# A change to a kernel

A Trainium2 kernel in raw Bass. Each change is traced through the code before it is run; then its result is given, and at the end why.

## The inputs

From the reference program:

~~~python
kernel_name = 'mk_gnn_resnorm_d2_gnn_r8_48f0ff'
~~~

The reference program's inputs, by name, type and shape:

~~~text
x: float32 [6250, 128]
src: int32 [206250]
dst: int32 [206250]
edge_attr_64: float32 [206250, 64]
L0_gnn_W_pre: float32 [320, 128]
L0_gnn_b_pre: float32 [128]
L0_gnn_W_post1: float32 [1664, 128]
L0_gnn_b_post1: float32 [128]
L0_gnn_W_post2: float32 [128, 128]
L0_gnn_b_post2: float32 [128]
L1_gnn_gcn_w: float32 [128, 128]
L1_gnn_gcn_b: float32 [128]
L1_gnn_gat_w: float32 [128, 256]
L1_gnn_att_src: float32 [2, 128]
L1_gnn_att_dst: float32 [2, 128]
L1_gnn_gat_b: float32 [128]
L1_gnn_ln_gamma: float32 [128]
L1_gnn_ln_beta: float32 [128]
~~~

## The kernel

This version passes the check below. Parts that the changes do not touch are left out, as marked.

~~~python
from contextlib import ExitStack
import concourse.bass as bass
from concourse import mybir
F32 = mybir.dt.float32
BF16 = mybir.dt.bfloat16
I32 = mybir.dt.int32
ALU = mybir.AluOpType
ACT = mybir.ActivationFunctionType
ds = bass.ds
N = 6250
E = 206250
NP = 6400
NB = NP // 128
CH = 512
NCH = (E + CH - 1) // CH
# ... lines 16 to 22 stand in the diff
EPS = 1e-5
GROUPS = [(g * 512, min(512, NP - g * 512)) for g in range((NP + 511) // 512)]
class Entry:
    def __init__(self, i, o):
        self.i, self.o = i, o
    def at(self, n=0):
        return self.i + (self.o + n)
    def slot(self, m):
        return self.o % m
    def uses(self, m, n=0):
        return (self.i + (self.o + m * (1 + n))) // m
    def first(self, m):
        return isinstance(self.i, int) and self.i + self.o < m
def pipeline(eng, T, U, D, stages):
    for i in range(D):
        for lag, f in stages:
            if i >= lag:
                f(Entry(i // U * U, i % U - lag))
    with eng.bass.Fori(D, T, U, engines=bass.OrderedEngineSet([eng.engine])) as i:
        for k in range(U):
            for lag, f in stages:
                f(Entry(i, k - lag))
    for k in range(D):
        for lag, f in stages:
            if k < lag:
                f(Entry(T, k - lag))
class Chain:
    def __init__(self, eng, sem):
        self.eng, self.sem, self.n = eng, sem, 0
# ... lines 52 to 54 left out
    def sync(self):
        self.eng.wait_ge(self.sem, self.n)
# ... lines 57 to 59 left out
def build(nc, d, out, upto=99):
    with ExitStack() as top:
        def sem(name):
            return top.enter_context(nc.semaphore(name))
        def sbt(stack, name, shape, dt=F32):
            return stack.enter_context(nc.sbuf_tensor(name, shape, dt))
        def pst(stack, name, shape, dt=F32):
            return stack.enter_context(nc.psum_tensor(name, shape, dt))
# ... lines 68 to 72 left out
        TBI = dram("TBI", [2 * TMAX], I32)
        TBF = dram("TBF", [TMAX], F32)
        X1D = dram("X1D", [NP, 128])
        XS = dram("XS", [NP, 128])
        TAB = dram("TAB", [NP, 130])
        ADT = dram("ADT", [NP, 2])
        DQ = dram("DQ", [3, NP])
# ... lines 80 to 86 stand in the diff
        ones = sbt(top, "ones", [128, 128])
        dinv = sbt(top, "dinv", [128, NB])
        onesb = sbt(top, "onesb", [128, 128], BF16)
        s_pool = sem("s_pool")
        s_sync = sem("s_sync")
        s_pad = sem("s_pad")
        with ExitStack() as ph:
            xT = acc[:, 0, :]
# ... lines 95 to 97 left out
            dn = sbt(ph, "dn", [128, COLS], I32)
            dp = sbt(ph, "dp", [128, COLS], I32)
            mk = sbt(ph, "mk", [128, COLS], BF16)
            mk2 = sbt(ph, "mk2", [128, COLS], BF16)
            rows = sbt(ph, "rows", [1, 8, NCH + 1])
# ... lines 103 to 113 stand in the diff
            p_idx = sem("p_idx")
            p_row = sem("p_row")
            p_c = sem("p_c")
            p_mm = sem("p_mm")
# ... lines 118 to 123 stand in the diff
            p_rw = sem("p_rw")
            p_msk = sem("p_msk")
            p_tab = sem("p_tab")
            p_fin = sem("p_fin")
            blk = ph.enter_context(nc.Block())
            @blk.sync
            def _(e):
                e.dma_start(wsd[:, 0, :], d["wpre"][0:128, :]).then_inc(p_in, 16)
                e.dma_start(wsd[:, 1, :], d["wpre"][128:256, :]).then_inc(p_in, 16)
                for k in range(2):
                    c = slice(k * NP // 2, (k + 1) * NP // 2)
                    e.dma_start(xT[:, c], d["xT"][:, c]).then_inc(p_x[k], 16)
                    if k == 0:
                        e.wait_ge(p_c, 9)
                        e.dma_start(bpre[0:1, :], d["bpre"].rearrange("(a n) -> a n", a=1)).then_inc(p_in, 16)
                for g in range(NB // 5):
                    e.wait_ge(p_ev, 5 * (g + 1))
                    for t, o in ((Atab, 0), (Btab, 128)):
                        e.dma_start(t[g * 640:(g + 1) * 640, :].rearrange("(b p) f -> p b f", p=128),
                                    stg[:, g % 2, :, o:o + 128]).then_inc(p_out[g % 2], 16)
                e.wait_ge(p_out[0], 16 * 2 * 5)
                e.wait_ge(p_out[1], 16 * 2 * 5)
            @blk.gpsimd
            def _(e):
                e.memset(ident[:, :], 0.0).then_inc(p_c, 1)
                e.wait_ge(p_c, 1)
                e.affine_select(out=ident[:, :], in_=ident[:, :], compare_op=ALU.not_equal, fill=1.0,
                                base=0, pattern=[[-1, 128]], channel_multiplier=1).then_inc(p_c, 1)
                e.memset(ones[:, :], 1.0).then_inc(p_c, 1)
                e.memset(onesb[:, :], 1.0).then_inc(p_c, 1)
                e.iota(iotaW[:, :], pattern=[[1, W]], base=0, channel_multiplier=0,
                       allow_small_or_imprecise_dtypes=True).then_inc(p_c, 1)
                e.iota(cols[:, 5:6], pattern=[[0, 1]], base=0, channel_multiplier=1,
# ... lines 157 to 165 stand in the diff
                e.dma_start(MM[1, :].rearrange("(p t) -> p t", p=128), mk2[:, :]).then_inc(p_fin, 16)
                e.wait_ge(p_tab, 2)
                e.dma_start(TBI.rearrange("(k j p) -> p k j", k=2, p=128), tabi[:, :, :], allow_slow_non_contiguous=True).then_inc(p_fin, 16)
                e.dma_start(TBF.rearrange("(j p) -> p j", p=128), tabf[:, 1, :], allow_slow_non_contiguous=True).then_inc(p_fin, 16)
                e.wait_ge(p_fin, 64)
                e.dma_start(tb[0:1, 0:2 * TMAX], TBI.rearrange("(a n) -> a n", a=1)).then_inc(p_fin, 16)
                e.dma_start(baseF[:, 0:TMAX], TBF.partition_broadcast(128)).then_inc(p_fin, 16)
                e.wait_ge(p_fin, 96)
            @blk.tensor
            def _(e):
                e.wait_ge(p_in, 48)
                e.wait_ge(p_c, 3)
                for b in range(NB):
                    e.wait_ge(p_x[2 * b // NB], 16)
                    if b >= 4:
                        e.wait_ge(p_ev, b - 3)
                    t = pw[b % 4]
                    xb = xT[:, b * 128:(b + 1) * 128]
                    e.matmul(t[:, 0:128], xb, wsd[:, 0, :], start=True, stop=True)
                    e.matmul(t[:, 128:256], xb, wsd[:, 1, :], start=True, stop=False)
                    e.matmul(t[:, 128:256], ones[:, :], bpre[:, :], start=False, stop=True).then_inc(p_mm, 1)
                    if b == 0:
                        e.wait_ge(p_rw, 1)
# ... lines 189 to 194 stand in the diff
                    e.dma_start(rowi[0:1, k, 0:NCH],
                                d["lin"][1:1 + EP].rearrange("(a c b) -> a c b", a=1, b=CH)[:, :, k * (CH - 1)],
                                allow_slow_non_contiguous=True).then_inc(p_row, 16)
                e.dma_start(dn[:, :], d["lin"][1:1 + EP].rearrange("(p t) -> p t", p=128)).then_inc(p_idx, 16)
                e.dma_start(dp[:, :], d["lin"][0:EP].rearrange("(p t) -> p t", p=128)).then_inc(p_idx, 16)
                for b in range(NB):
                    g = b // 5
                    e.wait_ge(p_mm, b + 1)
                    if b % 5 == 0 and g >= 2:
                        e.wait_ge(p_out[g % 2], 32 * (g // 2))
                    e.copy(stg[:, g % 2, b % 5, :], pw[b % 4][:, 0:256]).then_inc(p_ev, 1)
            @blk.vector
            def _(e):
# ... lines 208 to 224 left out
                for k, m in ((0, 2), (1, 3)):
                    o = rowi[0:1, 0, k:k + 1]
                    ch(e.tensor_scalar(o, rows[0:1, 5, NCH - 1:NCH], float(2 ** m - 1), None, ALU.add))
                    ch.sync()
                    ch(e.tensor_scalar(o, o, m, m, ALU.arith_shift_right, ALU.arith_shift_left))
                    ch.sync()
                    ch(e.tensor_scalar(tb[0:1, TK + k:TK + k + 1], o, float(-TLESS), None, ALU.add))
# ... lines 232 to 234 left out
                e.wait_ge(p_c, 8)
                ch(e.tensor_scalar(cols[:, 4:5], cols[:, 5:6], float(W), float(-W), ALU.is_ge, ALU.mult))
                ch.sync()
                ch(e.tensor_tensor(nid[:, :], cols[:, 5:6], cols[:, 4:5], ALU.add))
# ... lines 239 to 245 stand in the diff
                    ch(e.tensor_reduce(cols[:, 0:1], tmp[:, 0, :], mybir.AxisListType.X, ALU.add))
                    ch.sync()
                    ch(e.tensor_scalar(tabf[:, 0, j:j + 1], cols[:, 0:1], -1.0, None, ALU.add))
                    ch.sync()
                    ch(e.tensor_scalar(tmp[:, 0, :], iotaC[:, :], tabf[:, 0, j:j + 1], None, ALU.is_equal))
                    ch.sync()
                    for k in range(2):
                        ch(e.tensor_tensor(tmp[:, 1, :], tmp[:, 0, :], ob[:, k, :], ALU.mult))
                        ch.sync()
                        ch(e.tensor_reduce(cols[:, 1 + k:2 + k], tmp[:, 1, :], mybir.AxisListType.X, ALU.add))
# ... lines 256 to 258 left out
                    ch(e.tensor_scalar(cols[:, 4:5], cols[:, 3:4], float(W), cols[:, 2:3], ALU.mult, ALU.add))
                    ch.sync()
                    ch(e.tensor_scalar(tabf[:, 1, j:j + 1], cols[:, 4:5], float(N), None, ALU.min))
# ... lines 262 to 267 stand in the diff
                ch.sync()
                e.tensor_scalar(mk2[:, :], mk2[:, :], BIG, None, ALU.mult).then_inc(p_msk, 1)
                for b in range(0, NB, 10):
                    e.wait_ge(p_mm, b + 10)
                    ch(e.memset(acc[:, 0, b * 128:(b + 10) * 128], 0.0))
                ch.sync()
                e.wait_ge(p_z, 1)
        if upto < 1:
            return
        phase_l0(nc, d, locals())
        if upto < 2:
            return
        phase_n1(nc, d, locals())
# ... lines 281 to 289 stand in the diff
        phase_n3(nc, d, locals(), out)
def wait(e, s, v):
    if not isinstance(v, int) or v > 0:
        e.wait_ge(s, v)
# ... lines 294 to 296 left out
def kept(e, regs, j):
    return e.snap(regs[j.slot(len(regs))], min_val=0, max_val=N)
def wait_sync(e, s, v, pad):
    e.wait_ge(s, v)
# ... lines 301 to 306 stand in the diff
    return e.value_load(tb[0:1, ds(j.at() + TMAX, 1)], min_val=0, max_val=N)
def phase_l0(nc, d, v):
    sem, sbt, pst = v["sem"], v["sbt"], v["pst"]
    acc, baseF, tb = v["acc"], v["baseF"], v["tb"]
    ident, iotaW, nid, onesb = v["ident"], v["iotaW"], v["nid"], v["onesb"]
    Atab, Btab, MM = v["Atab"], v["Btab"], v["MM"]
    with ExitStack() as ph:
        meta = sbt(ph, "meta", [128, 4, 12], I32)
        ZR = sbt(ph, "ZR", [128, 4, CH])
        WB = sbt(ph, "WB", [128, 4, 128])
        dstb = sbt(ph, "dstb", [128, 4, CH], I32)
        mm2 = sbt(ph, "mm2", [128, 4, 2, CH], BF16)
        G = sbt(ph, "G", [128, 4, 4, 128])
        EE = sbt(ph, "EE", [128, 2, 2, CH])
        oh = sbt(ph, "oh", [128, 4, 4, W])
# ... lines 322 to 324 left out
        iob = sbt(ph, "iob", [128, 2, W])
        ST = sbt(ph, "ST", [128, 2, 2, CH])
        BS = sbt(ph, "BS", [128, 2, 2, CH])
        Z = [pst(ph, f"Z{k}", [128, CH]) for k in range(2)]
        ET = [pst(ph, f"ET{k}", [128, CH]) for k in range(2)]
        S1 = pst(ph, "S1", [128, 512])
        S2 = pst(ph, "S2", [128, 512])
        BK = [pst(ph, f"BK{k}", [128, CH]) for k in range(2)]
# ... lines 333 to 335 left out
        l_mt = [sem(f"l_mt{k}") for k in range(4)]
# ... lines 337 to 339 left out
        l_g = [sem(f"l_g{k}") for k in range(4)]
        s_iob = sem("l_iob")
# ... lines 342 to 357 left out
        s_pool = v["s_pool"]
        s_pad = v["s_pad"]
        s_sync = v["s_sync"]
        blk = ph.enter_context(nc.Block())
        U, D = 4, 8
        @blk.sync
        def _(e):
            for k in range(4):
                e.dma_start(WB[0:64, k, :], d["wpre"][256:320, :]).then_inc(l_we, 16)
            T = load_T(e, tb, 0)
            def loads(j):
# ... lines 369 to 373 left out
                before = 64 * j.uses(4, -1), j.at(-3)
                if not j.first(4):
                    wait_sync(e, l_g[k], before[0], s_sync)
                    wait_sync(e, s_d1, before[1], s_sync)
                e.dma_start(meta[:, k, :], src[0]).then_inc(l_mt[k], 16)
                if not j.first(4):
                    wait_sync(e, s_p1, before[1], s_sync)
# ... lines 381 to 385 left out
        def _(e):
            T = load_T(e, tb, 0)
            def gather(j):
                k = j.slot(4)
                wait(e, l_mt[k], 16 * j.uses(4))
                if not j.first(4):
                    wait(e, s_d2, j.at(-3))
                e.sem_inc(s_pool, 1)
                for s in range(4):
                    e.indirect_dma_start(G[:, k, s, :], None, Atab,
                                         bass.IndirectOffsetOnAxis(ap=meta[:, k, s:s + 1], axis=0)).then_inc(l_g[k], 16)
            pipeline(e, T, U, D, [(0, gather)])
        @blk.vector
        def _(e):
            e.memset(ST[:, :, :, :], 0.0).then_inc(s_i, 1)
            e.wait_ge(s_i, 1)
            T = load_T(e, tb, 0)
            def d1(j):
                k, q = j.slot(4), j.slot(2)
                e.tensor_scalar(iob[:, q, :], iotaW[:, :], baseF[:, ds(j.at(), 1)], None, ALU.add).then_inc(s_iob, 1)
                wait(e, l_db[k], 16 * j.uses(4))
                if not j.first(4):
                    wait(e, s_p1, j.at(-3))
                e.tensor_scalar(ZR[64:128, k, :], dstb[64:128, k, :], baseF[64:128, ds(j.at(), 1)], nid[64:128, 0:1],
                                ALU.subtract, ALU.is_equal).then_inc(s_zr, 1)
                wait(e, l_mt[k], 16 * j.uses(4))
# ... lines 412 to 416 left out
                wait(e, s_iob, j.at(1))
                e.tensor_tensor(oh[:, k, :, :], iob[:, q:q + 1, :].to_broadcast([128, 4, W]),
                                meta[:, k, 4:8].unsqueeze(2).to_broadcast([128, 4, W]),
                                ALU.is_equal).then_inc(s_d1, 1)
            def d2(j):
                wait(e, s_p1, j.at(1))
                wait(e, l_g[j.slot(4)], 64 * j.uses(4))
                if not j.first(2):
                    wait(e, s_p2, j.at(-1))
                e.tensor_tensor(EE[:, j.slot(2), 1, :], Z[j.slot(2)][:, :],
                                G[:, j.slot(4), :, :].rearrange("p s f -> p (s f)"), ALU.add).then_inc(s_d2, 1)
# ... lines 428 to 434 left out
            def d3(j):
                k, q = j.slot(4), j.slot(2)
                wait(e, s_p2t, j.at(1))
                wait(e, l_m[k], 16 * j.uses(4))
# ... lines 439 to 447 left out
            def d4(j, S, n, lo, s_in, s_out, b):
# ... lines 449 to 452 left out
                e.tensor_tensor(a, a, S, ALU.add).then_inc(s_out, 1)
# ... lines 454 to 459 left out
        def _(e):
            T = load_T(e, tb, 0)
# ... lines 462 to 471 left out
            def masks(j):
                c = chunk_of(e, tb, j)
                k = j.slot(4)
                if not j.first(4):
                    wait(e, s_d3, j.at(-3))
                    e.sem_inc(s_pad, 1)
                e.dma_start(mm2[:, k, :, :], MM[:, ds(c * CH, CH)].partition_broadcast(128)).then_inc(l_m[k], 16)
# ... lines 479 to 487 left out
        def _(e):
            e.wait_ge(l_we, 64)
            T = load_T(e, tb, 0)
            def p1(j):
                q, k = j.slot(2), j.slot(4)
                wait(e, s_zr, j.at(1))
                wait(e, l_in[k], 32 * j.uses(4))
                if not j.first(2):
                    wait(e, s_d2, j.at(-1))
                for s in range(4):
                    mm = e.matmul(Z[q][:, s * 128:(s + 1) * 128], ZR[:, k, s * 128:(s + 1) * 128], WB[:, k, :],
                                  start=True, stop=True)
                mm.then_inc(s_p1, 1)
            def p2(j):
# ... lines 502 to 505 left out
                for s in range(4):
                    mm = e.transpose(ET[q][:, s * 128:(s + 1) * 128], EE[:, q, 0, s * 128:(s + 1) * 128], ident[:, :])
                mm.then_inc(s_p2t, 1)
                if not j.first(1):
                    wait(e, s_d4a, j.at())
                for a in range(3):
                    for s in range(4):
                        lhs = EE[:, q, a, s * 128:(s + 1) * 128] if a < 2 else onesb[:, :]
                        rhs = oh[:, k, s, :] if a < 2 else ohb[:, q, s, :]
                        mm = e.matmul(S1[:, a * W:(a + 1) * W], lhs, rhs, start=(s == 0), stop=(s == 3))
                mm.then_inc(s_p2, 1)
            def p3(j):
# ... lines 518 to 521 left out
                for a in range(2):
                    for s in range(4):
                        mm = e.transpose(BK[a][:, s * 128:(s + 1) * 128], ST[:, q, a, s * 128:(s + 1) * 128], ident[:, :])
                mm.then_inc(s_p3, 1)
            def p4(j):
# ... lines 527 to 531 left out
                for a in range(2):
                    for s in range(4):
                        mm = e.matmul(S2[:, a * W:(a + 1) * W], BS[:, q, a, s * 128:(s + 1) * 128], ohl[:, k, s, :],
# ... lines 535 to 542 stand in the diff
def recycle(nc, used):
    with nc.Block() as blk:
        @blk.gpsimd
        def _(e):
            for s in used:
                e.sem_clear(s)
    for s in used:
        nc.release_semaphore(s)
def phase_n1(nc, d, v):
    sbt, pst = v["sbt"], v["pst"]
    used = []
    def sem(name):
        used.append(nc.alloc_semaphore(name=name))
        return used[-1]
    acc, ident, ones, dinv = v["acc"], v["ident"], v["ones"], v["dinv"]
    X1D, XS, DQ, DEG = v["X1D"], v["XS"], v["DQ"], v["DEG"]
    NG = len(GROUPS)
    with ExitStack() as ph:
# ... lines 561 to 581 left out
        TR = [pst(ph, f"TR{k}", [128, 512]) for k in range(2)]
        XT = pst(ph, "XT", [128, 512])
# ... lines 584 to 611 left out
        blk = ph.enter_context(nc.Block())
        def cols(g):
            o, n = GROUPS[g]
            return slice(o, o + n), n, n // 128
        @blk.sync
        def _(e):
            e.dma_start(DEG.rearrange("(a n) -> a n", a=1), acc[0:1, 2, :]).then_inc(s_dg, 16)
# ... lines 619 to 624 left out
            def load(g):
                c, n, _ = cols(g)
                if g >= 3:
                    e.wait_ge(s_h, g - 2)
                e.dma_start(xt[:, g % 3, 0:n], d["xT"][:, c]).then_inc(n_x[g % 3], 16)
                if g >= 3:
                    e.wait_ge(s_d, g - 2)
                if g == 0:
                    e.wait_ge(s_nm, 1)
                    e.dma_start(DQ.rearrange("q (b n) -> b q n", n=128), nm[:, 0:3, :]).then_inc(n_dq, 16)
                    e.wait_ge(n_dq, 16)
                e.dma_start(dq[:, g % 3, :, 0:n], DQ[:, c].partition_broadcast(128)).then_inc(n_q[g % 3], 16)
            def store(g):
                c, n, nb = cols(g)
                e.wait_ge(s_f2, g + 1)
                for t, s in ((X1D, x1), (XS, xs)):
                    e.dma_start(t[c, :].rearrange("(b p) f -> p b f", p=128), s[:, g % 2, 0:nb, :])\
                     .then_inc(n_o[g % 2], 16)
            steps(NG, [(0, load), (5, store)])
            for k in range(2):
                e.wait_ge(n_o[k], 32 * len(range(k, NG, 2)))
        @blk.vector
        def _(e):
# ... lines 648 to 713 left out
            def f1(g):
# ... lines 715 to 725 left out
            def f2(g):
# ... lines 727 to 744 left out
        def _(e):
# ... lines 746 to 769 left out
            def k(g):
                c, n, _ = cols(g)
                e.wait_ge(s_s, g + 1)
                e.copy(acc[:, 0, c], XT[:, 0:n]).then_inc(s_k, 1)
            steps(NG, [(2, h), (4, rs), (6, k), (0, roots)])
        @blk.tensor
        def _(e):
            e.wait_ge(s_dv, 1)
            e.transpose(DG[:, 0:NB], nm[:, 3, :], ident[0:NB, 0:NB]).then_inc(s_tq, 1)
# ... lines 779 to 785 left out
            def r(g):
# ... lines 787 to 791 left out
                for b in range(nb):
                    mm = e.transpose(TR[q][:, b * 128:(b + 1) * 128], rr[:, q, b * 128:(b + 1) * 128], ident[:, :])
                mm.then_inc(s_r, 1)
            def s(g):
# ... lines 796 to 799 left out
                for b in range(nb):
                    mm = e.transpose(XT[:, b * 128:(b + 1) * 128], xs[:, g % 2, b, :], ident[:, :])
                mm.then_inc(s_s, 1)
            def b(g):
# ... lines 804 to 812 left out
                for p, t in ((1, P1[q]), (2, PP[2]), (0, PP[0])):
# ... lines 814 to 817 left out
                    for k in range(4):
                        mm = e.matmul(t[:, 0:n], w1[:, 1 + 4 * p + k, :], agg[k],
                                      start=(p > 0 and k == 0), stop=(k == 3))
                mm.then_inc(s_b, 1)
            steps(NG, [(3, y), (4, r), (6, s), (1, b)])
# ... lines 823 to 910 stand in the diff
        gb = sbt(ph, "gb", [128, 3, 128])
        vv = sbt(ph, "vv", [128, 3, 2])
        tt = sbt(ph, "tt", [128, 2, 4, 128])
        zz = sbt(ph, "zz", [128, 2, 4, 128])
        ts = sbt(ph, "ts", [128, 4, 4, 130])
        adt = sbt(ph, "adt", [128, 4, 4, 2])
        bn = sbt(ph, "bn2", [128, 4, 6])
        mv = sbt(ph, "mv2", [128, 2, 4, 2])
        rs = sbt(ph, "rs2", [128, 2, 4])
        lr = sbt(ph, "lr", [1, 2, 512])
        Q = [pst(ph, f"Q{k}", [128, 512]) for k in range(2)]
# ... lines 922 to 928 stand in the diff
        s_vv = sem("m_vv")
        s_q = sem("m_q")
# ... lines 931 to 938 left out
        s_g = sem("m_g")
        s_v = sem("m_v")
        blk = ph.enter_context(nc.Block())
# ... lines 942 to 947 stand in the diff
            e.dma_start(gwT[:, :, :], d["gatwT"].rearrange("(h c) f -> c h f", h=2)).then_inc(w, 16)
            e.dma_start(at[:, 0, :], d["atts"]).then_inc(w, 16)
# ... lines 950 to 955 stand in the diff
                e.wait_ge(s_g, g + 1)
                e.dma_start(TAB[c, :].rearrange("(b p) f -> p b f", p=128), ts[:, q, 0:nb, :]).then_inc(s_o[q], 16)
                e.dma_start(ADT[c, :].rearrange("(b p) f -> p b f", p=128), adt[:, q, 0:nb, :]).then_inc(s_o[q], 16)
            steps(NG, [(0, store)])
            for k in range(4):
                e.wait_ge(s_o[k], 32 * len(range(k, NG, 4)))
        @blk.tensor
        def _(e):
            e.wait_ge(w, 112)
            for h in range(2):
# ... lines 966 to 973 stand in the diff
                    mm = e.matmul(Q[g % 2][:, b * 128:(b + 1) * 128], acc[:, 0, c.start + b * 128:c.start + (b + 1) * 128],
                                  gw[:, :], start=True, stop=True)
                mm.then_inc(s_q, 1)
            def t(g):
# ... lines 978 to 981 left out
                for b in range(nb):
                    mm = e.transpose(HT[:, b * 128:(b + 1) * 128], ts[:, g % 4, b, 0:128], ident[:, :])
                mm.then_inc(s_t, 1)
            def a(g):
# ... lines 986 to 988 left out
                if g >= 1:
                    e.wait_ge(s_g, g)
                for b in range(nb):
                    e.matmul(AB[:, b * 4:b * 4 + 4], acc[:, 1, c.start + b * 128:c.start + (b + 1) * 128],
                             vv[:, 0:2, :].rearrange("p k h -> p (k h)"), start=True, stop=True)
# ... lines 994 to 1010 stand in the diff
                e.wait_ge(s_q, g + 1)
                for b in range(nb):
                    o = c.start // 128 + b
                    ch(e.scalar_tensor_tensor(tt[:, q, b, :], Q[q][:, b * 128:(b + 1) * 128], dinv[:, o:o + 1],
                                              gb[:, 0, :], ALU.mult, ALU.add))
# ... lines 1016 to 1022 left out
                ch(e.tensor_scalar(rs[:, q, 0:nb], mv[:, q, 0:nb, 1], EPS, None, ALU.add))
                ch.raises(s_f1)
            def f2(g):
# ... lines 1026 to 1036 left out
                for b in range(nb):
                    ch(e.scalar_tensor_tensor(zz[:, q, b, :], tt[:, q, b, :], rs[:, q, b:b + 1], gb[:, 2, :],
                                              ALU.mult, ALU.add))
                ch.raises(s_f2)
            def gg(g):
# ... lines 1042 to 1044 left out
                AV = AB[:, 0:4 * nb].rearrange("p (b k) -> p b k", k=4)
                q = g % 4
                if g >= 4:
                    e.wait_ge(s_o[q], 32 * (g // 4))
                ch(e.tensor_copy(ts[:, q, 0:nb, 128:130], AV[:, :, 0:2]))
                ch(e.tensor_copy(adt[:, q, 0:nb, :], AV[:, :, 2:4]))
                e.wait_ge(s_lr, g + 1)
# ... lines 1052 to 1058 stand in the diff
                nb = cols(g)[2]
                e.wait_ge(s_f1, g + 1)
                e.activation(rs[:, g % 2, 0:nb], rs[:, g % 2, 0:nb], ACT.Sqrt).then_inc(s_rs, 1)
            def h(g):
                nb, q = cols(g)[2], g % 2
                e.wait_ge(s_f2, g + 1)
                if g >= 4:
                    e.wait_ge(s_o[g % 4], 32 * (g // 4))
                    e.wait_ge(s_t, g - 3)
                e.activation(ts[:, g % 4, 0:nb, 0:128], zz[:, q, 0:nb, :], ACT.Silu).then_inc(s_h, 1)
            def c1(g):
                c, n, nb = cols(g)
                e.wait_ge(s_t, g + 1)
                for h in range(2):
                    i = e.copy(acc[:, 1 + h, c], HT[:, 0:n])
                i.then_inc(s_c1, 1)
            def scaled(g):
                _, n, _ = cols(g)
                e.wait_ge(s_ab, g + 1)
                if g >= 1:
                    e.wait_ge(s_g, g)
                for h in range(2):
                    i = e.mul(lr[0:1, h, 0:n], LR[h][0:1, 0:n], 0.2)
                i.then_inc(s_lr, 1)
            steps(NG, [(2, c1), (1, h), (0, r), (3, scaled)])
def phase_gat(nc, d, v):
    sem, sbt, pst = v["sem"], v["sbt"], v["pst"]
    acc, baseF, tb, iotaW = v["acc"], v["baseF"], v["tb"], v["iotaW"]
    ident, ones, TAB, ADT = v["ident"], v["ones"], v["TAB"], v["ADT"]
    with ExitStack() as ph:
        meta = sbt(ph, "metat", [128, 8, 12], I32)
        G = sbt(ph, "Gt", [128, 8, 4, 130])
        ad = sbt(ph, "ad", [128, 8, 1])
        iob = sbt(ph, "iobt", [128, 2, W])
# ... lines 1093 to 1109 left out
        l_mt = [sem(f"g_mt{k}") for k in range(8)]
        l_g = [sem(f"g_g{k}") for k in range(8)]
        s_iob = sem("g_iob")
# ... lines 1113 to 1134 left out
        s_pool = v["s_pool"]
        s_sync = v["s_sync"]
        blk = ph.enter_context(nc.Block())
        U, D = 8, 8
        @blk.sync
        def _(e):
            T = load_T(e, tb, 1)
            def load(j):
                k = j.slot(8)
                c, b = chunk_of(e, tb, j), base_of(e, tb, j)
                before = 64 * j.uses(8, -1), j.at(-7)
                if not j.first(8):
                    wait_sync(e, l_g[k], before[0], s_sync)
                    for s in (s_nq, s_a1, s_lt0):
                        wait_sync(e, s, before[1], s_sync)
                e.dma_start(meta[:, k, :], d["meta"][ds(c, 1), :, :].rearrange("a p s -> (a p) s")).then_inc(l_mt[k], 16)
                for h in range(2):
                    e.dma_start(ad[h * W:(h + 1) * W, k, :], ADT[ds(b, W), h:h + 1],
                                allow_slow_non_contiguous=True).then_inc(l_mt[k], 16)
            pipeline(e, T, U, D, [(0, load)])
        @blk.gpsimd
        def _(e):
            T = load_T(e, tb, 1)
            def gather(j):
                k = j.slot(8)
                wait(e, l_mt[k], 48 * j.uses(8))
                if not j.first(8):
                    wait(e, s_t5, j.at(-7))
                e.sem_inc(s_pool, 1)
                for s in range(4):
                    e.indirect_dma_start(G[:, k, s, :], None, TAB,
                                         bass.IndirectOffsetOnAxis(ap=meta[:, k, s:s + 1], axis=0)).then_inc(l_g[k], 16)
            pipeline(e, T, U, D, [(0, gather)])
        @blk.vector
        def _(e):
            e.memset(neg[:, :], -1.0).then_inc(s_i, 1)
            T = load_T(e, tb, 1)
            base = {}
# ... lines 1173 to 1176 left out
            def window(j):
# ... lines 1178 to 1180 left out
                e.tensor_scalar(iob[:, q, :], iotaW[:, :], baseF[:, ds(j.at(), 1)], None, ALU.add).then_inc(s_iob, 1)
            def outside(j):
                k, q = j.slot(8), j.slot(2)
                wait(e, l_mt[k], 48 * j.uses(8))
                wait(e, s_iob, j.at(1))
# ... lines 1186 to 1190 left out
            def masked(j):
                k, q = j.slot(8), j.slot(2)
                wait(e, l_g[k], 64 * j.uses(8))
# ... lines 1194 to 1201 left out
            def highest(j):
                q = j.slot(2)
                wait(e, s_t1, j.at(1))
                e.tensor_reduce(lt[:, q, 0:1], MT[q][:, :], mybir.AxisListType.X, ALU.max).then_inc(s_mx, 1)
# ... lines 1206 to 1245 left out
            def add(j):
                wait(e, s_u1, j.at(1))
                for p, a, o in UD(base[1]):
                    i = e.tensor_tensor(a, a, sr(j, p, o), ALU.add)
                i.then_inc(s_u, 1)
# ... lines 1251 to 1253 left out
        def _(e):
            T = load_T(e, tb, 1)
# ... lines 1256 to 1337 left out
    sem, sbt, pst = v["sem"], v["sbt"], v["pst"]
    acc, ones, X1D = v["acc"], v["ones"], v["X1D"]
    NG = len(GROUPS)
# ... lines 1341 to 1356 left out
        s_o = [sem(f"o_o{k}") for k in range(2)]
        s_mm = sem("o_mm")
# ... lines 1359 to 1365 left out
        blk = ph.enter_context(nc.Block())
        def cols(g):
            o, n = GROUPS[g]
            return slice(o, o + n), n, n // 128
# ... lines 1370 to 1374 left out
            def load(g):
                c, n, nb = cols(g)
                if g >= 2:
                    e.wait_ge(s_y, g - 1)
                e.dma_start(x1[:, g % 2, 0:nb, :], X1D[c, :].rearrange("(b p) f -> p b f", p=128)).then_inc(s_x[g % 2], 16)
            def store(g):
                c, n, nb = cols(g)
                q = g % 2
                e.wait_ge(s_out, g + 1)
                full = (min(c.stop, N) - c.start) // 128
                if full:
                    e.dma_start(out[c.start:c.start + full * 128, :].rearrange("(b p) f -> p b f", p=128),
                                oo[:, q, 0:full, :]).then_inc(s_o[q], 16)
                else:
                    e.dma_start(out[c.start:N, :], oo[0:N - c.start, q, 0, :]).then_inc(s_o[q], 16)
# ... lines 1390 to 1393 left out
        def _(e):
            e.wait_ge(w, 64)
            def mm(g):
                c, n, nb = cols(g)
                q = g % 2
                if g >= 2:
                    e.wait_ge(s_f[0], g - 1)
                if g >= 1:
                    e.wait_ge(s_f[0], g)
                for b in range(nb):
                    cc = slice(c.start + b * 128, c.start + (b + 1) * 128)
                    for h in range(2):
                        e.matmul(H[h][q][:, b * 128:(b + 1) * 128], acc[:, 1 + h, cc], gw[:, h * 128:(h + 1) * 128],
                                 start=True, stop=True)
                        m = e.matmul(DN[:, 2 * b + h:2 * b + h + 1], acc[32:33, 3 + h, cc], ones[32:33, 0:1],
                                     start=True, stop=True)
                m.then_inc(s_mm, 1)
            steps(NG, [(0, mm)])
# ... lines 1412 to 1477 left out
        def _(e):
            def root(k):
                def f(g):
                    nb, q = cols(g)[2], g % 2
                    e.wait_ge(s_f[k], g + 1)
                    e.activation(rs[:, k, q, 0:nb], rs[:, k, q, 0:nb], ACT.Sqrt).then_inc(s_rs[k], 1)
                return f
            def h(g):
                nb, q = cols(g)[2], g % 2
                e.wait_ge(s_z, g + 1)
                e.activation(zz[:, q, 0:nb, :], zz[:, q, 0:nb, :], ACT.Silu).then_inc(s_h, 1)
            steps(NG, [(2, root(1)), (1, h), (0, root(0))])
# ... lines 1490 to 1522 left out
def make(nc, arrays, upto=99):
# ... lines 1524 to 1536 left out
~~~

## The check

Each version is built for the chip and then run in the instruction-level simulator with its race detector on. The run must end, and the outputs must be finite and agree with the reference within bounds. A version can fail by a data race, a semaphore race, a deadlock, NaN or inf, wrong values, a read of memory that it has not written, or a refusal by the build. The simulator fills memory that was never written with NaN and refuses most reads of bytes that still belong to an earlier tile.

## Change 1, to the kernel above

~~~diff
--- before.py
+++ after.py
@@ -16,7 +16,8 @@
 EP = NCH * CH
 COLS = EP // 128
 W = 64
-TMAX = 512
+TMAX = 640
+TJ = TMAX // 128
 TK = 2 * TMAX + 24
 TLESS = 64
 BIG = 1.0e30
@@ -80,7 +81,7 @@
         DEG = dram("DEG", [NP])
         acc = sbt(top, "acc", [128, 5, NP])
         baseF = sbt(top, "baseF", [128, TMAX + 16])
-        tb = sbt(top, "tb", [1, 2 * TMAX + 32], I32)
+        tb = sbt(top, "tb", [1, 2 * TMAX + 64], I32)
         ident = sbt(top, "ident", [128, 128])
         iotaW = sbt(top, "iotaW", [128, W])
         nid = sbt(top, "nid", [128, 1])
@@ -103,11 +104,15 @@
             rowi = sbt(ph, "rowi", [1, 2, NCH + 1], I32)
             ob = sbt(ph, "ob", [128, 2, NCH])
             iotaC = sbt(ph, "iotaC", [128, NCH])
-            tcol = sbt(ph, "tcol", [128, 4])
+            tcol = sbt(ph, "tcol", [128, TJ])
+            ends = sbt(ph, "ends", [128, len(GROUPS) - 1])
+            early = sbt(ph, "early", [128, len(GROUPS) - 1, TJ])
+            seg = sbt(ph, "seg", [1, 4, len(GROUPS)])
+            segi = sbt(ph, "segi", [1, len(GROUPS)], I32)
             tmp = sbt(ph, "tmp", [128, 2, NCH])
             cols = sbt(ph, "cols", [128, 6])
-            tabf = sbt(ph, "tabf", [128, 2, 4])
-            tabi = sbt(ph, "tabi", [128, 2, 4], I32)
+            tabf = sbt(ph, "tabf", [128, 2, TJ])
+            tabi = sbt(ph, "tabi", [128, 2, TJ], I32)
             pw = [pst(ph, f"pw{k}", [128, 512]) for k in range(4)]
             pb = [pst(ph, f"pb{k}", [128, 512]) for k in range(2)]
             p_in = sem("p_in")
@@ -118,6 +123,8 @@
             p_ev = sem("p_ev")
             p_x = [sem("p_x0"), sem("p_x1")]
             p_z = sem("p_z")
+            p_e = sem("p_e")
+            p_es = sem("p_es")
             p_out = [sem("p_out0"), sem("p_out1")]
             p_d = sem("p_d")
             p_bc = sem("p_bc")
@@ -157,9 +164,11 @@
                        allow_small_or_imprecise_dtypes=True).then_inc(p_c, 1)
                 e.iota(iotaC[:, :], pattern=[[1, NCH]], base=0, channel_multiplier=0,
                        allow_small_or_imprecise_dtypes=True).then_inc(p_c, 1)
-                e.iota(tcol[:, :], pattern=[[128, 4]], base=0, channel_multiplier=1,
+                e.iota(tcol[:, :], pattern=[[128, TJ]], base=0, channel_multiplier=1,
                        allow_small_or_imprecise_dtypes=True).then_inc(p_c, 1)
                 e.memset(bpre[:, :], 0.0).then_inc(p_c, 1)
+                e.iota(ends[:, :], pattern=[[512, len(GROUPS) - 1]], base=512, channel_multiplier=0,
+                       allow_small_or_imprecise_dtypes=True).then_inc(p_c, 1)
                 e.memset(acc[:, 1:5, :], 0.0).then_inc(p_z, 1)
                 e.wait_ge(p_msk, 2)
                 e.dma_start(MM[0, :].rearrange("(p t) -> p t", p=128), mk[:, :]).then_inc(p_fin, 16)
@@ -189,6 +198,10 @@
                         for k in range(2):
                             e.matmul(pb[k][:, 0:NCH], ones[0:1, :], rows[0:1, k, 0:NCH],
                                      start=True, stop=True).then_inc(p_bc, 1)
+                    if b == 40:
+                        e.wait_ge(p_e, 1)
+                        e.matmul(pb[0][0:1, 0:(len(GROUPS) - 1) * TJ], ones[:, 0:1],
+                                 early[:, :, :].rearrange("p g j -> p (g j)"), start=True, stop=True).then_inc(p_es, 1)
             @blk.scalar
             def _(e):
                 for k in range(2):
@@ -239,7 +252,7 @@
                 ch(e.tensor_copy(ob[:, 0, :], pb[0][:, 0:NCH]))
                 ch(e.tensor_copy(ob[:, 1, :], pb[1][:, 0:NCH]))
                 ch.sync()
-                for j in range(4):
+                for j in range(TJ):
                     t = tcol[:, j:j + 1]
                     ch(e.tensor_scalar(tmp[:, 0, :], ob[:, 0, :], t, None, ALU.is_le))
                     ch.sync()
@@ -262,6 +275,27 @@
                     ch.sync()
                 e.tensor_copy(tabi[:, :, :], tabf[:, :, :]).then_inc(p_tab, 1)
                 e.engine_nop().then_inc(p_tab, 1)
+                n = len(GROUPS)
+                e.wait_ge(p_c, 10)
+                ch.sync()
+                e.wait_ge(p_tab, 2)
+                e.tensor_tensor(early[:, :, :], tabf[:, 1:2, :].to_broadcast([128, n - 1, TJ]),
+                                ends[:, :].unsqueeze(2).to_broadcast([128, n - 1, TJ]), ALU.is_lt).then_inc(p_e, 1)
+                e.wait_ge(p_es, 1)
+                ch(e.tensor_reduce(seg[0:1, 0, 0:n - 1], pb[0][0:1, 0:(n - 1) * TJ].rearrange("p (g j) -> p g j", g=n - 1),
+                                   mybir.AxisListType.X, ALU.add))
+                ch(e.tensor_copy(seg[0:1, 0, n - 1:n], rows[0:1, 5, NCH - 1:NCH]))
+                ch(e.memset(seg[0:1, 1, :], 4.0))
+                ch.sync()
+                ch(e.tensor_scalar(segi[:, :], seg[0:1, 0, :], 3.0, None, ALU.add))
+                ch.sync()
+                ch(e.tensor_scalar(segi[:, :], segi[:, :], 2, 2, ALU.arith_shift_right, ALU.arith_shift_left))
+                ch.sync()
+                ch(e.tensor_copy(seg[0:1, 2, :], segi[:, :]))
+                ch.sync()
+                ch(e.tensor_tensor_scan(seg[0:1, 3, :], seg[0:1, 1, :], seg[0:1, 2, :], 4.0, ALU.add, ALU.max))
+                ch.sync()
+                ch(e.tensor_scalar(tb[0:1, TK + 2:TK + 2 + n], seg[0:1, 3, :], -4.0, None, ALU.add))
                 e.wait_ge(p_idx, 32)
                 e.tensor_tensor(mk[:, :], dn[:, :], dp[:, :], ALU.is_equal).then_inc(p_msk, 1)
                 ch(e.tensor_tensor(mk2[:, :], dn[:, :], dp[:, :], ALU.not_equal))
@@ -281,9 +315,6 @@
         if upto < 3:
             return
         phase_gcn(nc, d, locals())
-        if upto < 4:
-            return
-        phase_n2(nc, d, locals())
         if upto < 5:
             return
         phase_gat(nc, d, locals())
@@ -301,6 +332,8 @@
     e.sem_inc(pad, 1)
 def load_T(e, tb, k):
     return e.value_load(tb[0:1, TK + k:TK + k + 1], min_val=NCH - TLESS, max_val=TMAX - TLESS) + TLESS
+def load_end(e, tb, g):
+    return e.value_load(tb[0:1, TK + 2 + g:TK + 3 + g], min_val=0, max_val=TMAX - 4) + 4
 def chunk_of(e, tb, j):
     return e.value_load(tb[0:1, ds(j.at(), 1)], min_val=0, max_val=NCH - 1)
 def base_of(e, tb, j):
@@ -535,8 +568,10 @@
                                       start=(s == 0), stop=(s == 3))
                 mm.then_inc(s_p4, 1)
             pipeline(e, T, U, D, [(5, p3), (1, p1), (6, p4), (3, p2)])
-def steps(n, stages):
+def steps(n, stages, before=None):
     for i in range(n + max(lag for lag, _ in stages)):
+        if before is not None and i < n:
+            before(i)
         for lag, f in stages:
             if 0 <= i - lag < n:
                 f(i - lag)
@@ -823,88 +858,16 @@
     recycle(nc, used)
 def phase_gcn(nc, d, v):
     sem, sbt, pst = v["sem"], v["sbt"], v["pst"]
-    acc, baseF, tb, iotaW, XS = v["acc"], v["baseF"], v["tb"], v["iotaW"], v["XS"]
+    acc, ident, ones, dinv = v["acc"], v["ident"], v["ones"], v["dinv"]
+    baseF, tb, iotaW, XS = v["baseF"], v["tb"], v["iotaW"], v["XS"]
+    TAB, ADT = v["TAB"], v["ADT"]
+    NG = len(GROUPS)
     with ExitStack() as ph:
         meta = sbt(ph, "metac", [128, 4, 12], I32)
         G = sbt(ph, "Gc", [128, 4, 4, 128])
         oh = sbt(ph, "ohc", [128, 2, 4, W])
         iob = sbt(ph, "iobc", [128, 2, W])
         S = [pst(ph, f"Sc{k}", [128, 512]) for k in range(2)]
-        l_mt = [sem(f"c_mt{k}") for k in range(4)]
-        l_g = [sem(f"c_g{k}") for k in range(4)]
-        s_iob = sem("c_iob")
-        s_oh = sem("c_oh")
-        s_mm = sem("c_mm")
-        s_acc = sem("c_acc")
-        s_pool = v["s_pool"]
-        s_sync = v["s_sync"]
-        blk = ph.enter_context(nc.Block())
-        U, D = 4, 4
-        @blk.sync
-        def _(e):
-            T = load_T(e, tb, 0)
-            def load(j):
-                k = j.slot(4)
-                c = chunk_of(e, tb, j)
-                before = 64 * j.uses(4, -1), j.at(-3)
-                if not j.first(4):
-                    wait_sync(e, l_g[k], before[0], s_sync)
-                    wait_sync(e, s_oh, before[1], s_sync)
-                e.dma_start(meta[:, k, :], d["meta"][ds(c, 1), :, :].rearrange("a p s -> (a p) s")).then_inc(l_mt[k], 16)
-            pipeline(e, T, U, D, [(0, load)])
-        @blk.gpsimd
-        def _(e):
-            T = load_T(e, tb, 0)
-            def gather(j):
-                k = j.slot(4)
-                wait(e, l_mt[k], 16 * j.uses(4))
-                if not j.first(4):
-                    wait(e, s_mm, j.at(-3))
-                e.sem_inc(s_pool, 1)
-                for s in range(4):
-                    e.indirect_dma_start(G[:, k, s, :], None, XS,
-                                         bass.IndirectOffsetOnAxis(ap=meta[:, k, s:s + 1], axis=0)).then_inc(l_g[k], 16)
-            pipeline(e, T, U, D, [(0, gather)])
-        @blk.vector
-        def _(e):
-            T = load_T(e, tb, 0)
-            def onehot(j):
-                k, q = j.slot(4), j.slot(2)
-                e.tensor_scalar(iob[:, q, :], iotaW[:, :], baseF[:, ds(j.at(), 1)], None, ALU.add).then_inc(s_iob, 1)
-                wait(e, l_mt[k], 16 * j.uses(4))
-                if not j.first(2):
-                    wait(e, s_mm, j.at(-1))
-                wait(e, s_iob, j.at(1))
-                e.tensor_tensor(oh[:, q, :, :], iob[:, q:q + 1, :].to_broadcast([128, 4, W]),
-                                meta[:, k, 4:8].unsqueeze(2).to_broadcast([128, 4, W]),
-                                ALU.is_equal).then_inc(s_oh, 1)
-            def add(j):
-                b = base_of(e, tb, j)
-                wait(e, s_mm, j.at(1))
-                if not j.first(1):
-                    wait(e, s_acc, j.at())
-                a = acc[:, 0, ds(b, W)]
-                e.tensor_tensor(a, a, S[j.slot(2)][:, 0:W], ALU.add).then_inc(s_acc, 1)
-            pipeline(e, T, U, D, [(0, onehot), (1, add)])
-        @blk.tensor
-        def _(e):
-            T = load_T(e, tb, 0)
-            def mm(j):
-                k, q = j.slot(4), j.slot(2)
-                wait(e, s_oh, j.at(1))
-                wait(e, l_g[k], 64 * j.uses(4))
-                if not j.first(2):
-                    wait(e, s_acc, j.at(-1))
-                for s in range(4):
-                    m = e.matmul(S[q][:, 0:W], G[:, k, s, :], oh[:, q, s, :], start=(s == 0), stop=(s == 3))
-                m.then_inc(s_mm, 1)
-            pipeline(e, T, U, D, [(0, mm)])
-def phase_n2(nc, d, v):
-    sem, sbt, pst = v["sem"], v["sbt"], v["pst"]
-    acc, ident, ones, dinv = v["acc"], v["ident"], v["ones"], v["dinv"]
-    TAB, ADT = v["TAB"], v["ADT"]
-    NG = len(GROUPS)
-    with ExitStack() as ph:
         gw = sbt(ph, "gw", [128, 128])
         gwT = sbt(ph, "gwT", [128, 2, 128])
         at = sbt(ph, "at", [128, 2, 2])
@@ -922,7 +885,15 @@
         HT = pst(ph, "HT", [128, 512])
         AB = pst(ph, "AB", [128, 512])
         LR = [pst(ph, f"LR{k}", [128, 512]) for k in range(2)]
-        PV = pst(ph, "PV", [128, 512])
+        PV = AB[:, 500:504]
+        l_mt = [sem(f"c_mt{k}") for k in range(4)]
+        l_g = [sem(f"c_g{k}") for k in range(4)]
+        s_iob = sem("c_iob")
+        s_oh = sem("c_oh")
+        s_mm = sem("c_mm")
+        s_acc = sem("c_acc")
+        s_pool = v["s_pool"]
+        s_sync = v["s_sync"]
         w = sem("m_w")
         s_o = [sem(f"m_o{k}") for k in range(4)]
         s_pv = sem("m_pv")
@@ -942,6 +913,28 @@
         def cols(g):
             o, n = GROUPS[g]
             return slice(o, o + n), n, n // 128
+        def entries(e, ends, f):
+            def run(g):
+                if g == 0:
+                    for o in range(4):
+                        f(Entry(0, o))
+                with e.bass.Fori(ends[g - 1] if g else 4, ends[g], 4, engines=bass.OrderedEngineSet([e.engine])) as i:
+                    for o in range(4):
+                        f(Entry(i, o))
+            return run
+        @blk.gpsimd
+        def _(e):
+            T = load_end(e, tb, NG - 1)
+            def gather(j):
+                k = j.slot(4)
+                wait(e, l_mt[k], 16 * j.uses(4))
+                if not j.first(4):
+                    wait(e, s_mm, j.at(-3))
+                e.sem_inc(s_pool, 1)
+                for s in range(4):
+                    e.indirect_dma_start(G[:, k, s, :], None, XS,
+                                         bass.IndirectOffsetOnAxis(ap=meta[:, k, s:s + 1], axis=0)).then_inc(l_g[k], 16)
+            pipeline(e, T, 4, 4, [(0, gather)])
         @blk.sync
         def _(e):
             e.dma_start(gw[:, :], d["gcnw"]).then_inc(w, 16)
@@ -950,6 +943,16 @@
             e.dma_start(at[:, 1, :], d["attd"]).then_inc(w, 16)
             for k, t in enumerate(("gcnb", "gamma", "beta")):
                 e.dma_start(gb[:, k, :], d[t].partition_broadcast(128)).then_inc(w, 16)
+            T = load_end(e, tb, NG - 1)
+            def load(j):
+                k = j.slot(4)
+                c = chunk_of(e, tb, j)
+                before = 64 * j.uses(4, -1), j.at(-3)
+                if not j.first(4):
+                    wait_sync(e, l_g[k], before[0], s_sync)
+                    wait_sync(e, s_oh, before[1], s_sync)
+                e.dma_start(meta[:, k, :], d["meta"][ds(c, 1), :, :].rearrange("a p s -> (a p) s")).then_inc(l_mt[k], 16)
+            pipeline(e, T, 4, 4, [(0, load)])
             def store(g):
                 c, n, nb = cols(g)
                 q = g % 4
@@ -966,8 +969,19 @@
                 for k in range(2):
                     mm = e.matmul(PV[:, 2 * k + h:2 * k + h + 1], gwT[:, h, :], at[:, k, h:h + 1], start=True, stop=True)
             mm.then_inc(s_pv, 1)
+            ends = [load_end(e, tb, g) for g in range(NG)]
+            def mm(j):
+                k, q = j.slot(4), j.slot(2)
+                wait(e, s_oh, j.at(1))
+                wait(e, l_g[k], 64 * j.uses(4))
+                if not j.first(2):
+                    wait(e, s_acc, j.at(-1))
+                for s in range(4):
+                    m = e.matmul(S[q][:, 0:W], G[:, k, s, :], oh[:, q, s, :], start=(s == 0), stop=(s == 3))
+                m.then_inc(s_mm, 1)
             def q(g):
                 c, n, nb = cols(g)
+                e.wait_ge(s_acc, ends[g])
                 if g >= 2:
                     e.wait_ge(s_f1, g - 1)
                 for b in range(nb):
@@ -994,17 +1008,38 @@
                 for h in range(2):
                     mm = e.matmul(LR[h][0:1, 0:n], vv[:, 2, h:h + 1], acc[:, 1, c], start=True, stop=True)
                 mm.then_inc(s_ab, 1)
-            steps(NG, [(0, q), (2, t), (3, a)])
+            steps(NG, [(0, q), (2, t), (3, a)], entries(e, ends, mm))
         @blk.vector
         def _(e):
             ch = Chain(e, s_v)
             e.wait_ge(w, 112)
             ch(e.memset(acc[32:33, 3:5, :], 1.0))
             e.wait_ge(s_pv, 1)
-            ch(e.tensor_copy(vv[:, 0:2, :].rearrange("p k h -> p (k h)"), PV[:, 0:4]))
+            ch(e.tensor_copy(vv[:, 0:2, :].rearrange("p k h -> p (k h)"), PV[:, :]))
             ch.sync()
             ch(e.tensor_tensor(vv[:, 2, :], vv[:, 0, :], vv[:, 1, :], ALU.add))
             ch.raises(s_vv)
+            ends = [load_end(e, tb, g) for g in range(NG)]
+            def onehot(j):
+                k, q = j.slot(4), j.slot(2)
+                e.tensor_scalar(iob[:, q, :], iotaW[:, :], baseF[:, ds(j.at(), 1)], None, ALU.add).then_inc(s_iob, 1)
+                wait(e, l_mt[k], 16 * j.uses(4))
+                if not j.first(2):
+                    wait(e, s_mm, j.at(-1))
+                wait(e, s_iob, j.at(1))
+                e.tensor_tensor(oh[:, q, :, :], iob[:, q:q + 1, :].to_broadcast([128, 4, W]),
+                                meta[:, k, 4:8].unsqueeze(2).to_broadcast([128, 4, W]),
+                                ALU.is_equal).then_inc(s_oh, 1)
+            def add(j):
+                b = base_of(e, tb, j)
+                wait(e, s_mm, j.at(1))
+                if not j.first(1):
+                    wait(e, s_acc, j.at())
+                a = acc[:, 0, ds(b, W)]
+                e.tensor_tensor(a, a, S[j.slot(2)][:, 0:W], ALU.add).then_inc(s_acc, 1)
+            def entry(j):
+                onehot(j)
+                add(j)
             def f1(g):
                 c, n, nb = cols(g)
                 q = g % 2
@@ -1052,7 +1087,7 @@
                 for h in range(2):
                     ch(e.tensor_tensor(acc[0:1, 3 + h, c], lr[0:1, h, 0:n], LR[h][0:1, 0:n], ALU.max))
                 ch.raises(s_g)
-            steps(NG, [(1, f2), (0, f1), (3, gg)])
+            steps(NG, [(1, f2), (0, f1), (3, gg)], entries(e, ends, entry))
         @blk.scalar
         def _(e):
             def r(g):
~~~

### Trace

1. Diff in order.
 - `TMAX` 512 to 640, `TJ` = 5, `tb` 2*TMAX+64 words.
 - Prologue: `tcol`, `tabf`, `tabi` widened. New tiles are `ends`, `early`, `seg`, `segi`; new semaphores are `p_e`, `p_es`. An iota goes into `ends`.
 - PE: one extra matmul at `b == 40` into `pb[0]`.
 - Vector: table loop to TJ, then segment ends computed into `tb[TK+2 .. TK+14]`.
 - `phase_n2` call removed. `load_end` added. `steps` takes a `before` hook.
 - `phase_gcn` and `phase_n2` are merged. `PV` becomes `AB[:, 500:504]`. The gather sits on Pool. The meta loads sit on sync ahead of the stores. `mm` and `onehot`/`add` run per group through `entries`, and `q(g)` waits `s_acc >= ends[g]`.

2. Table sizes. `TK` = 1304. The new words are 1306..1318, inside `tb` of 1344. The Pool DMA writes `tb[0:1280]`, disjoint from them. `TBI` has 1280 words = 2*5*128, matching `tabi`. `TBF` has 640 = 5*128. These hold.

3. `p_c` counts: ident 1, select 2, ones 3, onesb 4, iotaW 5, cols 6, iotaC 7, tcol 8, bpre 9, ends 10. `wait_ge(p_c, 8)` still covers `tcol`, sync's wait for 9 still covers the `bpre` memset, and the new `wait_ge(p_c, 10)` covers `ends`.

4. Extra matmul. The stationary operand is `ones[:, 0:1]`; the moving operand is `early`, 12*5 = 60 columns; the output is one partition of `pb[0]`, 240 bytes. Does it race with the copies of `pb[0]` into `ob`? Those copies precede `ch.sync()` and the table loop. `early` with `p_e` comes later, and PE waits `p_e >= 1`. The vector read waits `p_es`. Could PE stalled at b = 40 starve vector before `p_e`? The printed vector waits on `p_mm` are after this point. Lines 208 to 224 are left out, but the rows it needs come from DMAs that scalar issues before its copies. No cycle shows.

5. Are the segment ends right? `early[p, g, j]` is `base < 512(g+1)`, and the sum counts table entries whose window starts before the end of group g. Padding entries have base clamped by `min` to 6250, above 6144, so they are not counted. The last element is the total from `rows[0:1, 5, NCH-1]`. Each is rounded up to 4, and the scan gives max(previous+4, value) from 4.0. So ends[0] >= 8, every end is a multiple of 4, and each exceeds its predecessor by at least 4. Hence `Fori(4, ends[0], 4)` and every later range has at least one trip, and `j.slot(4)` with a multiple-of-4 base is correct. Scan inputs `seg[.,1]` and `seg[.,2]` are both on partition 0. `seg[0:1, 1]` is memset and synced; `seg[.,2]` is synced.

6. Data order of the sums. Later entries start at base >= 512(g+1), so they cannot touch columns that `q(g)` reads. `q(g)` waits `s_acc >= ends[g]`, and `add` raises `s_acc` once per entry. With g = 0 the unrolled entries 0..3 plus the loop make exactly ends[0] increments. This is sound.

7. PSUM: S 2, Q 2, HT 1, AB 1, LR 2 = 8 banks, with PV inside AB. Columns used by `a(g)` are 0..15; PV is 500..503. The vector copy of PV precedes all adds in a strict FIFO queue, and PE's first AB write in `a(g)` comes after `q(0)`, which waits `s_acc`. PV's `start=True` matmuls clear only bits, and each output is a single-matmul group. No bank conflict follows.

8. SBUF for the merged phase: top tiles about 137.7 KB, gcn tiles 192+8192+2048+512, n2 tiles about 24 KB. The sum is near 172 KB against about 208 KiB usable. This fits.

9. Inner waits of one entry. Vector `onehot(j)` raises `s_oh` to j+1, PE `mm(j)` waits it and raises `s_mm`, and vector `add(j)` waits `s_mm >= j+1`. `oh[q]` needs `s_mm >= j-1`, already met. Inside an entry there is no cycle.

10. Group stages against entries. PE step g does entries up to ends[g], then `q(g)`, `t(g-2)`, `a(g-3)`. Vector step g does the same entries, `f2(g-1)`, `f1(g)`, `gg(g-3)`. Scalar step g does `c1(g-2)`, `h(g-1)`, `r(g)`, `scaled(g-3)`. `t(g-2)` transposes `ts`, written by `h(g-2)` in scalar step g-1. Among these three engines, each need is met by an earlier or the same step.

11. Now sync. It issues the weights, then `pipeline(e, T, 4, 4, [(0, load)])` over all T entries, and only afterwards defines `store` and runs `steps(NG, [(0, store)])`. Does anything wait on a store before the loads can end?
 - Scalar `h(g)`: `if g >= 4: e.wait_ge(s_o[g % 4], 32 * (g // 4))`. For g = 4 this is `s_o[0] >= 32`.
 - `s_o[k]` is raised only by the two DMAs in `store`, 16 each. So `h(4)` needs `store(0)`.
 - `store(0)` needs sync past the load of the last entry.
 - `load(j)` needs `s_oh >= j-3`, so it runs at most four entries ahead of vector's `onehot`, and it also needs the gather `l_g[k]`, which waits for PE's `s_mm`.

12. By hand. T is at least about NCH = 403 (`load_T` has `min_val=NCH - TLESS` before adding 64). For evenly spread destinations ends[g] is about 41(g+1). Scalar step 5 reaches `h(4)` and stops: `s_o[0]` = 0. PE step 6 runs entries to ends[6], about 287, and `q(6)`, whose Q slot needs `s_f1 >= 5`, available. Then it reaches `t(4)`, which transposes `ts[:, 0]`, the output of `h(4)`. Its wait is in left-out lines 978 to 981, so the stall is also sought in printed lines.

13. Printed route: scalar is stopped inside step 5 before `r(5)`, so `rs` for group 5 never gets its square root, and `s_rs` stays at 5. `c1(4)` never runs either. Vector's `f2(5)` uses `rs` after the root; its wait is in lines 1026 to 1036. Independently, `scaled(2)` is scalar's fourth item in step 5, behind `h(4)`, so `s_lr` stays at 2. Vector step 5 runs `f2(4)`, `f1(5)`, then `gg(2)`, which prints `e.wait_ge(s_lr, g + 1)`, that is `s_lr >= 3`. It never comes. Vector therefore stops in step 5 with `onehot` finished only to ends[5], about 246.

14. Close the loop. `s_oh` stays at ends[5], so sync stops at load j = ends[5]+4, about 250, far below T. Could ends[5] already be within four of T? Group 5 ends at node 3072 of 6250. The remaining nodes take at least about 50 windows of 64, for any spread that reaches them. And by step 5 every end exceeds its predecessor by at least 4, so T, which is ends[12] here, is at least 28 above ends[5] for any spread. So sync waits for vector, vector for scalar's `s_lr`, scalar for `s_o[0]`, and `s_o[0]` for sync's `store(0)`. This is a closed cycle that does not depend on timing.

15. Remaining places. `gg(4)` has the same `s_o` wait. The removed block's stores ran on a sync queue with no meta loads ahead of them, so the `s_o` waits were harmless there. The 13 held values of `ends` per engine may press on registers; the Trainium skill does not say how many are available.

16. Weighing. No earlier race or wrong value was found in the prologue or in groups 0 to 4. The four-engine cycle is certain on every schedule once group 4 needs its `ts` slot back. The forecast is a hang, with a small chance that the build objects to the register count first.

Verdict before the run: it deadlocks (chance of passing: 3 in 100).

### Result

The version deadlocked.

~~~text
DeadlockException: Deadlock detected!
simulate(): machine quiescent with 8 timeline(s) still parked — deadlock:
  Core 0: DVE waits for ACT, ACT waits for SP, SP waits for DVE.
  The program has branches, so an instruction said to be still to come may never run.
  Core 0: DVE is stuck at I-8061 (TensorTensor, kernel.py:1088): m_lr (Sem217) is 2 and must be >= 3. ACT I-9614 (Activation, kernel.py:1116) would add 1, but comes 7 instructions after I-9607, where ACT is stuck; 10 more instructions would add to it.
  Core 0: ACT is stuck at I-9607 (EventSemaphore, just before kernel.py:1103): m_o0 (Sem204) is 0 and must be >= 32. SP I-5268 (DMACopy, kernel.py:960) would add 16, but comes 34 instructions after I-5169, where SP is stuck; 7 more instructions would add to it.
  Core 0: SP is stuck at I-5169 (EventSemaphore, just before kernel.py:954): c_oh (Sem200) is 200 and must be >= 201. DVE I-8090 (TensorTensor, kernel.py:1030) would add 1, but comes 10 instructions after I-8061, where DVE is stuck; 27 more instructions would add to it.
  Core 0: PE is stuck at I-14866 (FusedRegOps, just before kernel.py:980): c_oh (Sem200) is 200 and must be >= 201. DVE I-8090 (TensorTensor, kernel.py:1030) would add 1, but comes 10 instructions after I-8061, where DVE is stuck; 27 more instructions would add to it.
  Core 0: PL is stuck at I-4982 (RegisterAlu, just before kernel.py:935): c_mt0 (Sem191) is 816 and must be >= 832. SP I-5174 (DMACopy, kernel.py:954) adds 16 on each pass of its loop, and 
~~~

## Trying a fix

Steps 11 to 14 found this cycle: DVE lacks `m_lr` 3, ACT lacks `m_o0` 32, SP lacks `c_oh` 201. One repair is to issue `store(0)` before the remaining loads finish. Scalar runs no entries and already waits on `s_g`, so the stores go there.

~~~diff
--- before.py
+++ after.py
@@ -954,13 +954,4 @@
                 e.dma_start(meta[:, k, :], d["meta"][ds(c, 1), :, :].rearrange("a p s -> (a p) s")).then_inc(l_mt[k], 16)
             pipeline(e, T, 4, 4, [(0, load)])
-            def store(g):
-                c, n, nb = cols(g)
-                q = g % 4
-                e.wait_ge(s_g, g + 1)
-                e.dma_start(TAB[c, :].rearrange("(b p) f -> p b f", p=128), ts[:, q, 0:nb, :]).then_inc(s_o[q], 16)
-                e.dma_start(ADT[c, :].rearrange("(b p) f -> p b f", p=128), adt[:, q, 0:nb, :]).then_inc(s_o[q], 16)
-            steps(NG, [(0, store)])
-            for k in range(4):
-                e.wait_ge(s_o[k], 32 * len(range(k, NG, 4)))
         @blk.tensor
         def _(e):
@@ -1116,5 +1107,13 @@
                     i = e.mul(lr[0:1, h, 0:n], LR[h][0:1, 0:n], 0.2)
                 i.then_inc(s_lr, 1)
-            steps(NG, [(2, c1), (1, h), (0, r), (3, scaled)])
+            def store(g):
+                c, n, nb = cols(g)
+                q = g % 4
+                e.wait_ge(s_g, g + 1)
+                e.dma_start(TAB[c, :].rearrange("(b p) f -> p b f", p=128), ts[:, q, 0:nb, :]).then_inc(s_o[q], 16)
+                e.dma_start(ADT[c, :].rearrange("(b p) f -> p b f", p=128), adt[:, q, 0:nb, :]).then_inc(s_o[q], 16)
+            steps(NG, [(2, c1), (1, h), (0, r), (3, scaled), (4, store)])
+            for k in range(4):
+                e.wait_ge(s_o[k], 32 * len(range(k, NG, 4)))
 def phase_gat(nc, d, v):
     sem, sbt, pst = v["sem"], v["sbt"], v["pst"]
~~~

Scalar issues `store(0)` in step 4, before `h(4)` in step 5. Its wait needs `gg(0)` in vector step 3, fed by `scaled(0)` in scalar step 3, so no wait points forward. Sync is left with loads alone, and scalar gains no held register. The final `s_o` waits move along with the stores. What remains is a fault that the hang hid, in later groups, in the attention phase with its larger tables, or in left-out waits. Chance of passing: 85 in 100.

The patched version passed the check.

The pass confirms that the hang is gone and no other fault shows in this check; the patched version was not run on a chip. The patch cures the cycle. Up to `store(11)` its `s_g` wait repeats the one in `scaled` of the same step; only `store(12)` and the final `s_o` waits are new to scalar. Sync gives up issuing stores. Another place is sync itself, with `load` run through `entries` and `store` lagging three groups behind, since `gg(g)` runs in vector step g+3 (not tried).

## Why change 1 failed

One engine meets its waits in program order, as the code and the message show. Before the change the stores of `phase_n2` had no meta loads ahead of them in their block on sync, so the `s_o` waits were met; these waits stay, as they protect the `ts` slots. A chip would hang too, since the Trainium skill's page "Debugging Trainium Hangs" lists an unsatisfiable set of semaphore waits as a cause (not run).

The trace in hindsight. The forecast was right. Steps 11, 13 and 14 found the reported cycle, down to `s_lr` stopping at 2.

Step 12 is false where "PE step 6 runs entries to ends[6], about 287", followed by `q(6)` and `t(4)`: PE stops at the first entry of step 6, since `s_oh` has not passed ends[5]. Its estimate "about 41(g+1)" is also off: ends[5] is 200, where step 13 has "about 246". Step 14's "about 250" should therefore be 204, which c_mt0 = 816 (51 loads of 16) confirms. Step 16's "four-engine cycle" is false: the cycle has three engines, DVE, ACT and SP, as step 14 traces and the message reports; PE and Pool are stuck behind it.

Step 15's register doubt is settled for the 13 held ends, because the build gave a program that was simulated, and the patched version passed with them still held. Step 12 admits that the wait of `t` was left out. Step 5's clamping of padding entries rests partly on left-out lines.

To carry over. When a change puts instructions ahead of others in one engine's queue, as here a whole loop of loads ahead of the stores, trace whether the waits of the earlier ones depend, through other engines, on an increment that only the later ones give.
